# A change to a kernel

A Trainium2 kernel in raw Bass. Each change is traced through the code before it is run; then its result is given, and at the end why.

## The inputs

The reference program's inputs, by name, type and shape:

~~~text
L0_attn_x: float32 [4, 1024, 128]
L0_attn_W_qkv: float32 [128, 384]
L0_attn_b_qkv: float32 [384]
L0_attn_W_out: float32 [128, 128]
L0_attn_b_out: float32 [128]
L0_ffn_W_exp: float32 [128, 512]
L0_ffn_b_exp: float32 [512]
L0_ffn_up_weights: float32 [9, 256, 2, 2]
L0_ffn_up_bias: float32 [512]
L0_ffn_down_weights: float32 [9, 256, 2, 2]
L0_ffn_W_con: float32 [512, 128]
L0_ffn_b_con: float32 [128]
L0_ffn_down_bias: float32 [128]
~~~

## The kernel

This version passes the check below.

~~~python
import math
from contextlib import ExitStack
import numpy as np
import concourse.bass as bass
from concourse import mybir
FP32 = mybir.dt.float32
BF16 = mybir.dt.bfloat16
ALU = mybir.AluOpType
ACT = mybir.ActivationFunctionType
AX = mybir.AxisListType
P = 128
B, N, E = 4, 1024, 128
H = 16
D = E // H
HG = 4
NG = H // HG
GROUPS = B * NG
KT = N // P
TILES = B * KT
QH = N // 2
QT = QH // P
UNITS = GROUPS * 2
PARTS = 3
PROD = PARTS * PARTS * D
ROWS = PROD + PARTS
VW = D + 1
HID = 512
HC = HID // P
STAGES = int(math.log2(HID))
EPS = 1e-5
ROT = (0, 1, 7)
MW = 96
LEAD = 10
STEPS = KT
TB = 512
BT = TB // P
BLOCKS = B * N // TB
def attention_ffn_kernel(nc, x, w_qkv, b_qkv, w_out, b_out, w_exp, b_exp, up_w, up_b, down_w,
                         w_con, b_con, down_b, out):
    q_dram = nc.dram_tensor("q_parts", (GROUPS, PARTS, D * HG, N), BF16, kind="Internal").ap()
    k_dram = nc.dram_tensor("k_parts", (GROUPS, PARTS, D * HG, N), BF16, kind="Internal").ap()
    v_dram = nc.dram_tensor("v_ones", (GROUPS, P, KT * HG * VW), FP32, kind="Internal").ap()
    o_dram = nc.dram_tensor("o_sums", (GROUPS, 2, HG * VW, QH), FP32, kind="Internal").ap()
    ctx = ExitStack()
    with ctx:
        def sb(name, shape, dt=FP32):
            return ctx.enter_context(nc.sbuf_tensor(name, shape, dt))
        def sem(name):
            return ctx.enter_context(nc.semaphore(name))
        wqkv = sb("wqkv", [P, 3 * E])
        wqk = sb("wqk", [P, 2, E])
        brow = sb("brow", [1, 3 * E])
        brow_qk = sb("brow_qk", [1, 2, E])
        bqk = sb("bqk", [P, 2])
        bv = sb("bv", [P, E])
        wout = sb("wout", [P, E])
        bout = sb("bout", [P, E])
        wexp = sb("wexp", [P, HID])
        wcon = sb("wcon", [P, HC, E])
        bexp = sb("bexp", [1, HID])
        upb = sb("upb", [1, HID])
        bcon = sb("bcon", [P, E])
        bdown = sb("bdown", [P, E])
        bffn = sb("bffn", [P, E])
        ident = sb("ident", [P, P])
        ident_bf = sb("ident_bf", [P, P], BF16)
        one = sb("one", [1, 1])
        neghalf = sb("neghalf", [P, KT])
        eps_c = sb("eps_c", [P, KT])
        carrier = sb("carrier", [P, 1])
        first_use = sb("first_use", [1, 1])
        wst = sb("wst", [P, 2, 4 * HID // 2])
        up_y = sb("up_y", [P, 2, HID])
        dn_y = sb("dn_y", [P, 2, HID])
        row_y = sb("row_y", [1, 2, HID])
        bf_t = sb("bf_t", [P, 2, HID])
        wdn = sb("wdn", [P, HC, E])
        bup = sb("bup", [P, HC])
        x_all = sb("x_all", [P, TILES, E])
        stats = sb("stats", [P, KT, 6])
        mv = sb("mv", [P, 2, KT, 2])
        veps = sb("veps", [P, KT])
        rstd = sb("rstd", [P, 2, KT])
        qx = sb("qx", [P, 2, 2, HG, QH], BF16)
        kx = sb("kx", [P, 2, HG, N], BF16)
        vg = sb("vg", [P, 2, KT, HG, VW])
        pr = sb("pr", [P, 4, 2, QH])
        mx = sb("mx", [P, 2, HG * QT, 2])
        negm = sb("negm", [P, HG * QT])
        mres = sb("mres", [P, HG * QT])
        mparts = sb("mparts", [P, MW], BF16)
        mrow = sb("mrow", [PARTS * HG * QT, P], BF16)
        xn = sb("xn", [P, KT, E])
        xt = sb("xt", [P, 2, N])
        qkf = sb("qkf", [P, 2, N])
        qkr = sb("qkr", [P, 2, N])
        osb = qkr[:, :, :].rearrange("p w (c t) -> p (w c) t", t=QH)
        qkp = sb("qkp", [P, 2, PARTS, 2, N], BF16)
        vst = sb("vst", [P, 2, NG, KT, HG, VW])
        o_in = sb("o_in", [2 * HG * VW, 2, 2, TB])
        rec = sb("rec", [P, BT * H])
        att = xn[:, 0:BT, :]
        att_t = xt[:, 0, 0:TB]
        yb = xn[:, BT:2 * BT, :]
        y2 = sb("y2", [P, BT, E])
        x1n = sb("x1n", [P, BT, E])
        x1t = sb("x1t", [P, TB])
        st3 = sb("st3", [P, 3, BT, 6])
        mv3 = sb("mv3", [P, 3, BT, 2])
        ve3 = sb("ve3", [P, 3, BT])
        nm3 = sb("nm3", [P, 3, BT])
        rs3 = sb("rs3", [P, 3, BT])
        nb3 = sb("nb3", [P, 3, BT])
        zeros = sb("zeros", [P, 2, BT])
        gt = qkf[:, :, :].rearrange("p w (c t) -> p (w c) t", t=TB)
        ps = ctx.enter_context(nc.psum_tensor("ps", [P, 8, 512], FP32))
        w_attn_loaded = sem("w_attn_loaded")
        w_ffn_loaded = sem("w_ffn_loaded")
        w_out_loaded = sem("w_out_loaded")
        x_loaded = [sem(f"x_loaded{b}") for b in range(B)]
        consts_ready = sem("consts_ready")
        ones_cleared = sem("ones_cleared")
        perm_ready = sem("perm_ready")
        setup_mm = sem("setup_mm")
        setup_copied = sem("setup_copied")
        stats_ready = sem("stats_ready")
        mv_ready = sem("mv_ready")
        veps_ready = sem("veps_ready")
        rstd_ready = sem("rstd_ready")
        xn_ready = sem("xn_ready")
        xt_mm = sem("xt_mm")
        xt_ready = sem("xt_ready")
        qk_mm = sem("qk_mm")
        v_mm = sem("v_mm")
        qkf_ready = sem("qkf_ready")
        v_copied = sem("v_copied")
        part1_ready = sem("part1_ready")
        res1_ready = sem("res1_ready")
        part2_ready = sem("part2_ready")
        part3_ready = sem("part3_ready")
        parts_stored = [sem(f"parts_stored{s}") for s in range(2)]
        kq_loaded = [sem(f"kq_loaded{s}") for s in range(2)]
        v_loaded = [sem(f"v_loaded{s}") for s in range(2)]
        max_scores = sem("max_scores")
        max_read = sem("max_read")
        mchain = sem("mchain")
        m_rows_loaded = sem("m_rows_loaded")
        exp_scores = sem("exp_scores")
        exp_done = sem("exp_done")
        pv_done = sem("pv_done")
        o_bank_free = sem("o_bank_free")
        o_stored = [sem(f"o_stored{s}") for s in range(2)]
        bf_loaded = [sem(f"bf_loaded{s}") for s in range(2)]
        bf_step = sem("bf_step")
        ffn_mm = sem("ffn_mm")
        ffn_w_ready = sem("ffn_w_ready")
        o_in_loaded = [sem(f"o_in_loaded{s}") for s in range(2)]
        o_tr = sem("o_tr")
        rec_ready = sem("rec_ready")
        att_ready = sem("att_ready")
        att_tr = sem("att_tr")
        att_t_ready = sem("att_t_ready")
        y_mm = sem("y_mm")
        y_read = sem("y_read")
        st_ready = sem("st_ready")
        mv_pair = sem("mv_pair")
        pool_pair = sem("pool_pair")
        rs_pair = sem("rs_pair")
        y_normed = sem("y_normed")
        x1_ready = sem("x1_ready")
        x1n_ready = sem("x1n_ready")
        x1_tr = sem("x1_tr")
        x1t_ready = sem("x1t_ready")
        h_mm = sem("h_mm")
        gelu_done = sem("gelu_done")
        y2_mm = sem("y2_mm")
        y2_read = sem("y2_read")
        st_out = sem("st_out")
        mv_out = sem("mv_out")
        pool_out = sem("pool_out")
        rs_out = sem("rs_out")
        y2_normed = sem("y2_normed")
        res_ready = sem("res_ready")
        vones_ready = sem("vones_ready")
        lnc_ready = sem("lnc_ready")
        res_stored = [sem(f"res_stored{s}") for s in range(2)]
        block = ctx.enter_context(nc.Block())
        N_ATTN_W, N_FFN_W = 3, 6
        STORES = 2 * PARTS + 1
        KQ = 16 * (2 * PARTS + PARTS * PARTS)
        MROW = 16 * PARTS
        OST = 16 * HG
        CH = 5
        STEP_IT = 4 * STEPS
        TURNS = UNITS * STEPS // STEP_IT
        TURN_FILLS = 4 * (4 * STEPS + 1)
        assert TURN_FILLS % len(ROT) == 0
        BF_STEPS = 3 * 3 * STAGES + 2
        HBANK = (2, 3, 4, 6)
        def fill_of(c, k):
            return 4 * c + k + (max(c - 2, 0) // STEPS)
        def fill_of_m(u, last=False):
            return fill_of(u * STEPS + STEPS - 1, 3) + 1 + (0 if last else 8)
        @block.sync
        def _(sp):
            for b in range(B):
                sp.dma_start(x_all[:, b * KT:(b + 1) * KT, :],
                             x[b].rearrange("(t p) e -> p t e", p=P)).then_inc(x_loaded[b], 16)
                if b == 0:
                    sp.dma_start(wqkv[:, :], w_qkv).then_inc(w_attn_loaded, 16)
                    sp.dma_start(brow[:, :], b_qkv.rearrange("(o n) -> o n", o=1)).then_inc(w_attn_loaded, 16)
                    sp.dma_start(bv[:, :], b_qkv[2 * E:].partition_broadcast(P)).then_inc(w_attn_loaded, 16)
            sp.dma_start(wout[:, :], w_out).then_inc(w_out_loaded, 16)
            sp.dma_start(bout[:, :], b_out.partition_broadcast(P)).then_inc(w_out_loaded, 16)
            def load_group(slot, group):
                for j in range(PARTS):
                    r = j * PARTS * D
                    for half in range(2):
                        sp.dma_start(qx[r:r + PARTS * D, slot, half, :, :],
                                     q_dram[bass.ds(group, 1), :, :, half * QH:(half + 1) * QH]
                                     .rearrange("o i (e h) t -> (o i e) h t", h=HG)).then_inc(kq_loaded[slot], 16)
                    for i in range(PARTS):
                        sp.dma_start(kx[r + i * D:r + (i + 1) * D, slot].rearrange("r h t -> r (h t)"),
                                     k_dram[bass.ds(group, 1), j].rearrange("o (e h) t -> (o e) (h t)", h=HG)
                                     ).then_inc(kq_loaded[slot], 16)
            def load_v(slot, group):
                sp.dma_start(vg[:, slot].rearrange("p t h c -> p (t h c)"),
                             v_dram[bass.ds(group, 1)].rearrange("o p f -> (o p) f")).then_inc(v_loaded[slot], 16)
            def load_m_rows(turn, du, last=False):
                sp.wait_ge(max_read, turn * TURN_FILLS + fill_of_m(du, last) + 1)
                slot, half = (du // 2) % 2, du % 2
                for i in range(PARTS):
                    sp.dma_start(qx[PROD + i:PROD + i + 1, slot, half, :, :].rearrange("o h t -> o (h t)"),
                                 mrow[i * HG * QT:(i + 1) * HG * QT, :]).then_inc(m_rows_loaded, 16)
            def store_o(turn, du):
                half = du % 2
                sp.wait_ge(o_bank_free, turn * 4 + du + 2)
                for h in range(HG):
                    sp.dma_start(o_dram[bass.ds(turn * 2 + du // 2, 1), half, h * VW:(h + 1) * VW, :]
                                 .rearrange("o c t -> (o c) t"),
                                 osb[32 * h:32 * h + VW, du, :]).then_inc(o_stored[half], 16)
            def load_o(bt, half):
                for j in range(2):
                    sp.dma_start(o_in[:, half, j, :],
                                 o_dram[bass.ds(bt * NG + 2 * j, 2), half, :, :]).then_inc(o_in_loaded[half], 16)
            def store_res(bt, half):
                sp.wait_ge(res_ready, bt * 2 + half + 1)
                sp.dma_start(out[bass.ds(bt, 1), half * TB:(half + 1) * TB, :]
                             .rearrange("o (t p) e -> p (o t) e", p=P),
                             x_all[:, bass.ds((bt * 2 + half) * BT, BT), :]
                             ).then_inc(res_stored[half], 16)
            def turn_dmas(turn, last):
                load_m_rows(turn, 1)
                store_o(turn, 0)
                load_m_rows(turn, 2)
                if not last:
                    sp.wait_ge(exp_scores, turn * 2 * STEP_IT + STEP_IT)
                    load_group(0, turn * 2 + 2)
                store_o(turn, 1)
                if not last:
                    sp.wait_ge(pv_done, turn * STEP_IT + STEP_IT // 2)
                    load_v(0, turn * 2 + 2)
                load_m_rows(turn, 3, last)
                if last:
                    for t in (2, 3):
                        sp.wait_ge(o_tr, t - 1)
                        load_o(t // 2, t % 2)
                store_o(turn, 2)
                if not last:
                    load_m_rows(turn, 4)
                    sp.wait_ge(exp_scores, turn * 2 * STEP_IT + 2 * STEP_IT)
                    load_group(1, turn * 2 + 3)
                store_o(turn, 3)
                if not last:
                    sp.wait_ge(pv_done, turn * STEP_IT + STEP_IT)
                    load_v(1, turn * 2 + 3)
            def store_parts(b):
                s = b % 2
                for i, ready in enumerate((part1_ready, part2_ready, part3_ready)):
                    for w, dst in ((0, q_dram), (1, k_dram)):
                        sp.wait_ge(ready, 2 * b + w + 1)
                        sp.dma_start(dst[b * NG:(b + 1) * NG, i, :, :], qkp[:, s, i, w, :]
                                     ).then_inc(parts_stored[s], 16)
                    if i == 0:
                        sp.wait_ge(v_copied, b + 1)
                        sp.dma_start(v_dram[b * NG:(b + 1) * NG, :, :].rearrange("g p f -> p g f"),
                                     vst[:, s].rearrange("p g t h c -> p g (t h c)")).then_inc(parts_stored[s], 16)
            store_parts(0)
            store_parts(1)
            sp.wait_ge(ones_cleared, 1)
            sp.wait_ge(parts_stored[0], 16 * STORES)
            for slot in range(2):
                load_group(slot, slot)
                load_v(slot, slot)
            store_parts(2)
            store_parts(3)
            for s in range(2):
                sp.wait_ge(parts_stored[s], 16 * STORES * (B // 2))
            load_m_rows(0, 0)
            with sp.Fori(0, TURNS - 1) as turn:
                turn_dmas(turn, False)
            for half in range(2):
                sp.wait_ge(o_stored[half], OST * 3 * NG)
                load_o(0, half)
            turn_dmas(TURNS - 1, True)
            for t in (4, 5):
                sp.wait_ge(o_tr, t - 1)
                load_o(t // 2, t % 2)
            for half in range(2):
                sp.wait_ge(o_stored[half], OST * GROUPS)
            for t in (6, 7):
                sp.wait_ge(o_tr, t - 1)
                load_o(t // 2, t % 2)
                store_res(0, t % 2)
            with sp.Fori(1, B) as bt:
                for half in range(2):
                    store_res(bt, half)
            for half in range(2):
                sp.wait_ge(res_stored[half], 16 * B)
        @block.gpsimd
        def _(pool):
            nc.gpsimd.memset(ident[:, :], 0.0).then_inc(consts_ready, 1)
            nc.gpsimd.memset(ident_bf[:, :], 0.0).then_inc(consts_ready, 1)
            nc.gpsimd.memset(one[:, :], 1.0).then_inc(consts_ready, 1)
            nc.gpsimd.memset(neghalf[:, :], -0.5).then_inc(consts_ready, 1)
            nc.gpsimd.memset(eps_c[:, :], EPS).then_inc(consts_ready, 1)
            nc.gpsimd.memset(mparts[:, PARTS * HG * QT:], 0.0).then_inc(consts_ready, 1)
            pool.wait_ge(consts_ready, 6)
            nc.gpsimd.memset(mv3[:, :, :, :].rearrange("p n t c -> p (n t c)"), 1.0).then_inc(lnc_ready, 1)
            nc.gpsimd.memset(zeros[:, :, :], 0.0).then_inc(lnc_ready, 1)
            for m in (ident, ident_bf):
                nc.gpsimd.affine_select(out=m[:, :], in_=m[:, :], compare_op=ALU.not_equal, fill=1.0,
                                        base=0, pattern=[[-1, P]], channel_multiplier=1).then_inc(consts_ready, 1)
            def batch_rstd(b):
                pool.wait_ge(mv_ready, b + 1)
                nc.gpsimd.tensor_tensor(veps[:, :], mv[:, b % 2, :, 1], eps_c[:, :], ALU.add).then_inc(veps_ready, 1)
                pool.wait_ge(veps_ready, b + 1)
                if b > 1:
                    pool.wait_ge(xn_ready, b - 1)
                nc.gpsimd.tensor_tensor(rstd[:, b % 2, :], veps[:, :], neghalf[:, :], ALU.pow).then_inc(rstd_ready, 1)
            batch_rstd(0)
            nc.gpsimd.memset(vst[:, :, :, :, :, :].rearrange("p s g t h c -> p (s g t h c)"),
                             math.sqrt(E)).then_inc(vones_ready, 1)
            pool.wait_ge(vones_ready, 1)
            batch_rstd(1)
            pool.wait_ge(rstd_ready, 2)
            nc.gpsimd.memset(kx[64:96, :, :, :].rearrange("p s h t -> p (s h t)"), 1.0).then_inc(ones_cleared, 1)
            pool.wait_ge(ones_cleared, 1)
            for b in range(B):
                if b + 2 < B:
                    batch_rstd(b + 2)
                for w in range(2):
                    pool.wait_ge(part2_ready, 2 * b + w + 1)
                    if b > 0 or w > 0:
                        pool.wait_ge(part3_ready, 2 * b + w)
                    nc.gpsimd.tensor_tensor(qkp[:, b % 2, 2, w, :], qkr[:, w, :], qkp[:, b % 2, 1, w, :],
                                            ALU.subtract).then_inc(part3_ready, 1)
            steps = [0]
            def then(ins):
                ins.then_inc(bf_step, 1)
                steps[0] += 1
                pool.wait_ge(bf_step, steps[0])
            def butterfly(y_in, y_out, w, stride, rows, transposed):
                nb = HID // (2 * stride)
                y = y_in.rearrange("p (n r j) -> p n r j", r=2, j=stride)
                wv = w.rearrange("p (n j c) -> p n c j", j=stride, c=4)
                shape = [rows, nb, 2, stride]
                for r in range(2):
                    c = slice(2 * r, 2 * r + 2) if transposed else slice(r, r + 3, 2)
                    then(nc.gpsimd.tensor_tensor(
                        bf_t[0:rows, r, :].rearrange("p (n o j) -> p n o j", o=2, j=stride),
                        y[:, :, r:r + 1, :].to_broadcast(shape), wv[:, :, c, :], ALU.mult))
                then(nc.gpsimd.tensor_tensor(y_out, bf_t[0:rows, 0, :], bf_t[0:rows, 1, :], ALU.add))
            def load_stage(n):
                w, stage = (up_w, n) if n < STAGES else (down_w, 2 * STAGES - 1 - n)
                pool.dma_start(wst[:, n % 2, :],
                               w[stage].rearrange("k o i -> (k o i)").partition_broadcast(P)
                               ).then_inc(bf_loaded[n % 2], 16)
            load_stage(0)
            load_stage(1)
            pool.wait_ge(w_ffn_loaded, 16 * N_FFN_W)
            pool.wait_ge(setup_copied, 2)
            for n in range(2 * STAGES):
                pool.wait_ge(bf_loaded[n % 2], 16 * (n // 2 + 1))
                w = wst[:, n % 2, :]
                k = n % STAGES
                if n < STAGES:
                    butterfly(wexp[:, :] if k == 0 else up_y[:, (k + 1) % 2, :], up_y[:, k % 2, :], w,
                              2 ** k, P, False)
                    butterfly(bexp[:, :] if k == 0 else row_y[:, (k + 1) % 2, :], row_y[:, k % 2, :], w[0:1, :],
                              2 ** k, 1, False)
                else:
                    butterfly(dn_y[:, (k + 1) % 2, :], dn_y[:, k % 2, :], w, 2 ** (STAGES - 1 - k), P, True)
                if n + 2 < 2 * STAGES:
                    load_stage(n + 2)
            then(nc.gpsimd.tensor_tensor(row_y[:, 1, :], row_y[:, 0, :], upb[:, :], ALU.add))
            then(nc.gpsimd.tensor_tensor(bffn[:, :], bcon[:, :], bdown[:, :], ALU.add))
            assert steps[0] == BF_STEPS
            pool.wait_ge(lnc_ready, 2)
            def scales(norms, n, ready, local, done, used, value):
                rows = len(range(*norms.indices(3)))
                pool.wait_ge(ready, n + 1)
                nc.gpsimd.tensor_tensor(ve3[:, norms, :], mv3[:, norms, :, 1],
                                        eps_c[:, 0:rows * BT].rearrange("p (r t) -> p r t", t=BT),
                                        ALU.add).then_inc(local, 1)
                nc.gpsimd.tensor_tensor(nm3[:, norms, :], zeros[:, 0:rows, :], mv3[:, norms, :, 0],
                                        ALU.subtract).then_inc(local, 1)
                pool.wait_ge(local, n * 3 + 2)
                if used is not None:
                    pool.wait_ge(used, value)
                nc.gpsimd.tensor_tensor(rs3[:, norms, :], ve3[:, norms, :],
                                        neghalf[:, 0:rows * BT].rearrange("p (r t) -> p r t", t=BT),
                                        ALU.pow).then_inc(local, 1)
                pool.wait_ge(local, n * 3 + 3)
                nc.gpsimd.tensor_tensor(nb3[:, norms, :], nm3[:, norms, :], rs3[:, norms, :],
                                        ALU.mult).then_inc(done, 1)
            def add_x(t, y, ready, done):
                pool.wait_ge(ready, t + 1)
                nc.gpsimd.tensor_tensor(x_all[:, bass.ds(t * BT, BT), :], x_all[:, bass.ds(t * BT, BT), :], y,
                                        ALU.add).then_inc(done, 1)
            def turn_pool(k, front, pair, back, first=False, last=False):
                if pair:
                    scales(slice(0, 2), k + 2, mv_pair, pool_pair, rs_pair, None if first else x1n_ready,
                           None if first else k + 1)
                if front:
                    add_x(k + 2, yb[:, :, :], y_normed, x1_ready)
                if back:
                    scales(slice(2, 3), k - 1, mv_out, pool_out, rs_out, None, 0)
                    if not last:
                        add_x(k - 1, y2[:, :, :], y2_normed, res_ready)
            turn_pool(-2, True, True, False, first=True)
            turn_pool(-1, True, True, False, first=True)
            turn_pool(0, True, True, False)
            with pool.Fori(1, BLOCKS - 2) as k:
                turn_pool(k, True, True, True)
            turn_pool(BLOCKS - 2, False, True, True)
            turn_pool(BLOCKS - 1, False, False, True)
            turn_pool(BLOCKS, False, False, True, last=True)
        @block.scalar
        def _(act):
            act.dma_start(wexp[:, :], w_exp).then_inc(w_ffn_loaded, 16)
            act.dma_start(wcon[:, :, :], w_con.rearrange("(c p) e -> p c e", p=P)).then_inc(w_ffn_loaded, 16)
            act.dma_start(bexp[:, :], b_exp.rearrange("(o n) -> o n", o=1)).then_inc(w_ffn_loaded, 16)
            act.dma_start(upb[:, :], up_b.rearrange("(o n) -> o n", o=1)).then_inc(w_ffn_loaded, 16)
            act.dma_start(bcon[:, :], b_con.partition_broadcast(P)).then_inc(w_ffn_loaded, 16)
            act.dma_start(bdown[:, :], down_b.partition_broadcast(P)).then_inc(w_ffn_loaded, 16)
            act.wait_ge(consts_ready, 8)
            nc.scalar.copy(first_use[:, :], one[:, :])
            def copy_xt(b):
                for k in range(2):
                    act.wait_ge(xt_mm, 2 * b + k + 1)
                    nc.scalar.copy(xt[:, b % 2, k * 512:(k + 1) * 512], ps[:, k, :]).then_inc(xt_ready, 1)
            def add_bias(b, w):
                act.wait_ge(qk_mm, 2 * b + w + 1)
                if b > 0:
                    act.wait_ge(res1_ready, 2 * b + w - 1)
                nc.scalar.activation(qkf[:, w, :].rearrange("p (k n) -> p k n", k=2),
                                     ps[:, 2 + 2 * w:4 + 2 * w, :], ACT.Identity,
                                     bias=bqk[:, w:w + 1]).then_inc(qkf_ready, 1)
            def part1(b, w):
                act.wait_ge(qkf_ready, 2 * b + w + 1)
                if b > 1:
                    act.wait_ge(parts_stored[b % 2], 16 * STORES * (b // 2))
                nc.scalar.copy(qkp[:, b % 2, 0, w, :], qkf[:, w, :]).then_inc(part1_ready, 1)
            def part2(b, w):
                act.wait_ge(res1_ready, 2 * b + w + 1)
                nc.scalar.copy(qkp[:, b % 2, 1, w, :], qkr[:, w, :]).then_inc(part2_ready, 1)
            copy_xt(0)
            act.wait_ge(setup_copied, 1)
            for b in range(B):
                add_bias(b, 0)
                part1(b, 0)
                add_bias(b, 1)
                if b + 1 < B:
                    copy_xt(b + 1)
                part1(b, 1)
                part2(b, 0)
                part2(b, 1)
            act.wait_ge(setup_mm, 2)
            nc.scalar.copy(dn_y[:, 1, :], ps[:, 0, :]).then_inc(setup_copied, 1)
            def copy_o(turn, du):
                act.wait_ge(pv_done, turn * STEP_IT + STEPS * (du + 1))
                if du == 3:
                    act.wait_ge(o_stored[0], turn * (2 * OST) + 2 * OST)
                    act.wait_ge(o_stored[1], turn * (2 * OST) + OST)
                nc.scalar.copy(osb[:, du, :], ps[:, 6, :]).then_inc(o_bank_free, 1)
            def weights(turn):
                for s in range(STEP_IT):
                    if s % STEPS == 1 and s > 1:
                        copy_o(turn, s // STEPS - 1)
                    for j in range(2):
                        n = 2 * s + j
                        act.wait_ge(exp_scores, turn * 2 * STEP_IT + n + 1)
                        if j == 0 and s > 1:
                            act.wait_ge(pv_done, turn * STEP_IT + s - 1)
                        nc.scalar.activation(pr[:, n % 4, :, :], ps[:, 2 + 2 * j:4 + 2 * j, :],
                                             ACT.Exp).then_inc(exp_done, 1)
                copy_o(turn, 3)
            act.wait_ge(o_bank_free, 1)
            with act.Fori(0, TURNS - 1) as turn:
                weights(turn)
            weights(TURNS - 1)
            act.wait_ge(ffn_w_ready, 2)
            def copy_x1(t):
                act.wait_ge(x1_tr, t + 1)
                nc.scalar.copy(x1t[:, :], ps[:, 7, :]).then_inc(x1t_ready, 1)
            def gelu(t, c):
                act.wait_ge(h_mm, t * HC + c + 1)
                nc.scalar.activation(gt[:, c, :], ps[:, HBANK[c], :], ACT.Gelu,
                                     bias=bup[:, c:c + 1]).then_inc(gelu_done, 1)
            def copy_att(t):
                act.wait_ge(att_tr, t + 1)
                nc.scalar.copy(att_t[:, :], ps[:, 7, :]).then_inc(att_t_ready, 1)
            def norm0(k):
                act.wait_ge(rs_pair, k + 3)
                for tt in range(BT):
                    last = nc.scalar.activation(x1n[:, tt, :], x_all[:, bass.ds((k + 1) * BT + tt, 1), :]
                                                .rearrange("p o e -> p (o e)"), ACT.Identity,
                                                bias=nb3[:, 0, tt:tt + 1], scale=rs3[:, 0, tt:tt + 1])
                last.then_inc(x1n_ready, 1)
            def norm2(t):
                act.wait_ge(rs_out, t + 1)
                for tt in range(BT):
                    last = nc.scalar.activation(y2[:, tt, :], y2[:, tt, :], ACT.Identity,
                                                bias=nb3[:, 2, tt:tt + 1], scale=rs3[:, 2, tt:tt + 1])
                last.then_inc(y2_normed, 1)
            def turn_act(k, front, mid, ffn, back):
                if ffn:
                    for c in range(HC):
                        gelu(k, c)
                if front:
                    copy_att(k + 3)
                if mid:
                    norm0(k)
                    copy_x1(k + 1)
                if back:
                    norm2(k - 1)
            copy_x1(0)
            turn_act(0, True, True, True, False)
            with act.Fori(1, BLOCKS - 3) as k:
                turn_act(k, True, True, True, True)
            for k in range(BLOCKS - 3, BLOCKS):
                turn_act(k, False, k + 1 < BLOCKS, k < BLOCKS, True)
        @block.vector
        def _(dve):
            def batch_stats(b):
                dve.wait_ge(x_loaded[b], 16)
                for t in range(KT):
                    last = nc.vector.bn_stats(stats[:, t, :], x_all[:, b * KT + t, :])
                last.then_inc(stats_ready, 1)
                dve.wait_ge(stats_ready, b + 1)
                for t in range(KT):
                    last = nc.vector.bn_aggr(mv[:, b % 2, t, :], stats[:, t, :])
                last.then_inc(mv_ready, 1)
            def batch_xn(b):
                dve.wait_ge(rstd_ready, b + 1)
                dve.wait_ge(mv_ready, b + 1)
                if b > 0:
                    dve.wait_ge(xt_mm, 2 * b)
                for t in range(KT):
                    last = nc.vector.tensor_scalar(xn[:, t, :], x_all[:, b * KT + t, :], mv[:, b % 2, t, 0:1],
                                                   rstd[:, b % 2, t:t + 1], ALU.subtract, ALU.mult)
                last.then_inc(xn_ready, 1)
            batch_stats(0)
            dve.wait_ge(w_attn_loaded, 16 * N_ATTN_W)
            for w in range(2):
                nc.vector.tensor_copy(wqk[:, w, :].rearrange("p (g e h) -> p g e h", e=D, h=HG),
                                      wqkv[:, w * E:(w + 1) * E].rearrange("p (g h e) -> p g e h", e=D, h=HG)
                                      ).then_inc(perm_ready, 1)
                nc.vector.tensor_copy(brow_qk[:, w, :].rearrange("p (g e h) -> p g e h", e=D, h=HG),
                                      brow[:, w * E:(w + 1) * E].rearrange("p (g h e) -> p g e h", e=D, h=HG)
                                      ).then_inc(perm_ready, 1)
            batch_xn(0)
            dve.wait_ge(setup_mm, 1)
            nc.vector.tensor_copy(bqk[:, :], ps[:, 7, 0:2]).then_inc(setup_copied, 1)
            batch_stats(1)
            batch_xn(1)
            def residual(b, w):
                dve.wait_ge(part1_ready, 2 * b + w + 1)
                if b > 0:
                    dve.wait_ge(part2_ready, 2 * b + w - 1)
                    dve.wait_ge(part3_ready, 2 * b + w - 1)
                nc.vector.tensor_tensor(qkr[:, w, :], qkf[:, w, :], qkp[:, b % 2, 0, w, :],
                                        ALU.subtract).then_inc(res1_ready, 1)
            dve.wait_ge(vones_ready, 1)
            for b in range(B):
                s = b % 2
                residual(b, 0)
                if b + 2 < B:
                    batch_stats(b + 2)
                residual(b, 1)
                dve.wait_ge(v_mm, b + 1)
                if b > 1:
                    dve.wait_ge(parts_stored[s], 16 * STORES * (b // 2))
                for t in range(KT):
                    last = nc.vector.tensor_tensor(
                        vst[:, s, :, t, :, 0:D],
                        ps[:, 6 + t // 4, (t % 4) * P:(t % 4 + 1) * P].rearrange("p (g h e) -> p g h e", h=HG, e=D),
                        bv[:, :].rearrange("p (g h e) -> p g h e", h=HG, e=D), ALU.add)
                last.then_inc(v_copied, 1)
                if b + 2 < B:
                    batch_xn(b + 2)
            dve.wait_ge(v_copied, B)
            nc.vector.memset(ps[:, 6, :], 0.0).then_inc(o_bank_free, 1)
            def split_maxima(turn, du, step):
                if step == 0:
                    dve.wait_ge(max_read, turn * TURN_FILLS + fill_of(du * STEPS + STEPS - 1, 3) + 1)
                    ins = nc.vector.tensor_reduce(negm[:, :], mx[:, du % 2, :, :], AX.X, ALU.max, negate=True)
                else:
                    dve.wait_ge(mchain, turn * (4 * CH) + du * CH + step)
                if step == 1:
                    ins = nc.vector.tensor_copy(mparts[:, 0:HG * QT], negm[:, :])
                if step == 2:
                    ins = nc.vector.tensor_tensor(mres[:, :], negm[:, :], mparts[:, 0:HG * QT], ALU.subtract)
                if step == 3:
                    ins = nc.vector.tensor_copy(mparts[:, HG * QT:2 * HG * QT], mres[:, :])
                if step == 4:
                    ins = nc.vector.tensor_tensor(mparts[:, 2 * HG * QT:3 * HG * QT], mres[:, :],
                                                  mparts[:, HG * QT:2 * HG * QT], ALU.subtract)
                ins.then_inc(mchain, 1)
            def copy_m(turn, du, last=False):
                n = fill_of_m(du, last)
                dve.wait_ge(max_scores, turn * TURN_FILLS + n + 1)
                nc.vector.tensor_copy(mrow[:, :], ps[:, ROT[n % 3], :].bitcast(BF16)[0:PARTS * HG * QT, 0:P]
                                      ).then_inc(max_read, 1)
            def maxima(turn, c):
                r, u = c % STEPS, c // STEPS
                for k in range(4):
                    n = fill_of(c, k)
                    dve.wait_ge(max_scores, turn * TURN_FILLS + n + 1)
                    col = (r // 2) * QT + (r % 2) * 2 + k // 2
                    nc.vector.tensor_reduce(mx[:, u % 2, col, k % 2:k % 2 + 1], ps[:, ROT[n % 3], :], AX.X,
                                            ALU.max).then_inc(max_read, 1)
                    if c >= STEPS and 4 * r + k < CH:
                        split_maxima(turn, u - 1, 4 * r + k)
                if r == 1 and c > 1:
                    copy_m(turn, u - 1)
            for c in range(LEAD):
                maxima(0, c)
            with dve.Fori(0, TURNS - 1) as turn:
                for s in range(STEP_IT):
                    maxima(turn, s + LEAD)
            for s in range(STEP_IT - LEAD):
                maxima(TURNS - 1, s + LEAD)
            for step in range(CH):
                split_maxima(TURNS - 1, 3, step)
            copy_m(TURNS - 1, 3, True)
            dve.wait_ge(w_out_loaded, 32)
            dve.wait_ge(bf_step, BF_STEPS)
            dve.wait_ge(ffn_mm, 2)
            nc.vector.tensor_copy(wdn[:, :, :].rearrange("p c e -> p (c e)"), ps[:, 7, :]).then_inc(ffn_w_ready, 1)
            nc.vector.tensor_copy(bup[:, :], ps[:, 0, 0:HC]).then_inc(ffn_w_ready, 1)
            def divide(t):
                dve.wait_ge(o_tr, t + 1)
                o = ps[:, 0:2, 0:2 * H * VW].rearrange("p k (t c) -> p k t c", c=VW)
                r = rec[:, :].rearrange("p (k t) -> p k t", k=2)
                nc.vector.reciprocal(r, o[:, :, :, D]).then_inc(rec_ready, 1)
                dve.wait_ge(rec_ready, t + 1)
                nc.vector.tensor_tensor(att.rearrange("p (k t) (h d) -> p k (t h) d", k=2, d=D),
                                        o[:, :, :, 0:D], r.unsqueeze(3).to_broadcast([P, 2, 2 * H, D]),
                                        ALU.mult).then_inc(att_ready, 1)
            def read_y(t, first=False):
                if not first:
                    dve.wait_ge(x1_ready, t)
                dve.wait_ge(y_mm, t + 1)
                nc.vector.tensor_tensor(yb, ps[:, 0, :].rearrange("p (t e) -> p t e", e=E),
                                        bout[:, :].unsqueeze(1).to_broadcast([P, BT, E]), ALU.add
                                        ).then_inc(y_read, 1)
            def pair_stats(k, two, one, div):
                if one:
                    read_y(k + 2, first=not two)
                if two:
                    dve.wait_ge(x1_ready, k + 2)
                    for tt in range(BT):
                        last = nc.vector.bn_stats(st3[:, 0, tt, :], x_all[:, bass.ds((k + 1) * BT + tt, 1), :]
                                                  .rearrange("p o e -> p (o e)"))
                if one:
                    dve.wait_ge(y_read, k + 3)
                    for tt in range(BT):
                        last = nc.vector.bn_stats(st3[:, 1, tt, :], yb[:, tt, :])
                last.then_inc(st_ready, 1)
                if div:
                    divide(k + 3)
                dve.wait_ge(st_ready, k + 3)
                nc.vector.tensor_copy(carrier[:, :], st3[:, 1, 0, 0:1])
                for norm in ((0,) if two else ()) + ((1,) if one else ()):
                    for tt in range(BT):
                        last = nc.vector.bn_aggr(mv3[:, norm, tt, :], st3[:, norm, tt, :])
                last.then_inc(mv_pair, 1)
            def norm1(k):
                dve.wait_ge(rs_pair, k + 3)
                for tt in range(BT):
                    last = nc.vector.tensor_scalar(yb[:, tt, :], yb[:, tt, :], mv3[:, 1, tt, 0:1],
                                                   rs3[:, 1, tt:tt + 1], ALU.subtract, ALU.mult)
                last.then_inc(y_normed, 1)
            def out_stats(t, first=False):
                if not first:
                    dve.wait_ge(res_ready, t)
                dve.wait_ge(y2_mm, t + 1)
                nc.vector.tensor_tensor(y2[:, :, :], ps[:, 5, :].rearrange("p (t e) -> p t e", e=E),
                                        bffn[:, :].unsqueeze(1).to_broadcast([P, BT, E]), ALU.add
                                        ).then_inc(y2_read, 1)
                dve.wait_ge(y2_read, t + 1)
                for tt in range(BT):
                    last = nc.vector.bn_stats(st3[:, 2, tt, :], y2[:, tt, :])
                last.then_inc(st_out, 1)
                dve.wait_ge(st_out, t + 1)
                nc.vector.tensor_copy(carrier[:, :], st3[:, 2, 0, 0:1])
                for tt in range(BT):
                    last = nc.vector.bn_aggr(mv3[:, 2, tt, :], st3[:, 2, tt, :])
                last.then_inc(mv_out, 1)
            def copy_att(t):
                dve.wait_ge(att_tr, t + 1)
                nc.vector.tensor_copy(att_t, ps[:, 7, :]).then_inc(att_t_ready, 1)
            divide(0)
            copy_att(0)
            pair_stats(-2, False, True, True)
            copy_att(1)
            norm1(-2)
            pair_stats(-1, True, True, True)
            copy_att(2)
            for tt in range(BT):
                if tt == 0:
                    dve.wait_ge(rs_pair, 2)
                last = nc.vector.tensor_scalar(x1n[:, tt, :], x_all[:, tt, :], mv3[:, 0, tt, 0:1],
                                               rs3[:, 0, tt:tt + 1], ALU.subtract, ALU.mult)
            last.then_inc(x1n_ready, 1)
            norm1(-1)
            def turn_dve(k, div, one, two, back):
                if two:
                    pair_stats(k, two, one, div)
                if back:
                    out_stats(k - 1, first=back == 1)
                if one:
                    norm1(k)
            turn_dve(0, True, True, True, 0)
            turn_dve(1, True, True, True, 1)
            with dve.Fori(2, BLOCKS - 3) as k:
                turn_dve(k, True, True, True, 2)
            for k in range(BLOCKS - 3, BLOCKS + 1):
                turn_dve(k, False, k + 2 < BLOCKS, k + 1 < BLOCKS, 2)
            dve.wait_ge(rs_out, BLOCKS)
            for tt in range(BT):
                last = nc.vector.tensor_scalar(y2[:, tt, :], y2[:, tt, :], mv3[:, 2, tt, 0:1],
                                               rs3[:, 2, tt:tt + 1], ALU.subtract, ALU.mult)
            last.then_inc(y2_normed, 1)
            dve.wait_ge(y2_normed, BLOCKS)
            nc.vector.tensor_tensor(x_all[:, (BLOCKS - 1) * BT:, :], x_all[:, (BLOCKS - 1) * BT:, :], y2[:, :, :],
                                    ALU.add).then_inc(res_ready, 1)
        @block.tensor
        def _(pe):
            pe.wait_ge(perm_ready, 4)
            pe.wait_ge(consts_ready, 8)
            for w in range(2):
                last = nc.tensor.matmul(ps[:, 7, w:w + 1], brow_qk[0:1, w, :], one[:, :], start=True, stop=True)
            last.then_inc(setup_mm, 1)
            def transpose_xn(b):
                pe.wait_ge(xn_ready, b + 1)
                for t in range(KT):
                    last = nc.tensor.transpose(ps[:, t // 4, (t % 4) * P:(t % 4 + 1) * P], xn[:, t, :], ident[:, :])
                    if t % 4 == 3:
                        last.then_inc(xt_mm, 1)
            transpose_xn(0)
            for b in range(B):
                pe.wait_ge(xt_ready, 2 * b + 2)
                for w in range(2):
                    if b > 0:
                        pe.wait_ge(qkf_ready, 2 * b + w - 1)
                    for k in range(2):
                        last = nc.tensor.matmul(ps[:, 2 + 2 * w + k, :], wqk[:, w, :],
                                                xt[:, b % 2, k * 512:(k + 1) * 512], start=True, stop=True)
                    last.then_inc(qk_mm, 1)
                if b + 1 < B:
                    transpose_xn(b + 1)
                if b == 0:
                    pe.wait_ge(setup_copied, 1)
                else:
                    pe.wait_ge(v_copied, b)
                for t in range(KT):
                    last = nc.tensor.matmul(ps[:, 6 + t // 4, (t % 4) * P:(t % 4 + 1) * P],
                                            xt[:, b % 2, t * P:(t + 1) * P], wqkv[:, 2 * E:3 * E],
                                            start=True, stop=True)
                last.then_inc(v_mm, 1)
            pe.wait_ge(w_ffn_loaded, 16 * N_FFN_W)
            for c in range(HC):
                last = nc.tensor.transpose(ps[:, 0, c * P:(c + 1) * P], wcon[:, c, :], ident[:, :])
            last.then_inc(setup_mm, 1)
            pe.wait_ge(setup_copied, 2)
            pe.wait_ge(qkf_ready, 2 * B)
            pe.wait_ge(v_copied, B)
            pe.wait_ge(o_bank_free, 1)
            def transpose_m(turn, du, last=False):
                n = fill_of_m(du, last)
                pe.wait_ge(mchain, turn * (4 * CH) + (du + 1) * CH)
                pe.wait_ge(max_read, turn * TURN_FILLS + n - 2)
                nc.tensor.transpose(ps[:, ROT[n % 3], :].bitcast(BF16)[0:MW, 0:P], mparts[:, :],
                                    ident_bf[:, :]).then_inc(max_scores, 1)
            def max_fill(turn, c, k):
                r, slot, j, half = c % STEPS, (c // (2 * STEPS)) % 2, k // 2, k % 2
                if c % (2 * STEPS) == 0 and k == 0:
                    pe.wait_ge(kq_loaded[slot], (turn + c // STEP_IT + 1) * KQ)
                h, qt, qhalf = r // 2, (r % 2) * 2 + j, (c // STEPS) % 2
                n = fill_of(c, k)
                if n > 2:
                    pe.wait_ge(max_read, turn * TURN_FILLS + n - 2)
                nc.tensor.matmul(ps[:, ROT[n % 3], :], qx[0:PROD, slot, qhalf, h, qt * P:(qt + 1) * P],
                                 kx[0:PROD, slot, h, half * 512:(half + 1) * 512],
                                 start=True, stop=True).then_inc(max_scores, 1)
                if r == 1 and k == 3 and c > 1:
                    transpose_m(turn, c // STEPS - 1)
            def score_pair(turn, s, j):
                slot, half, kt = s // (2 * STEPS), s // STEPS % 2, s % STEPS
                if kt == 0 and j == 0:
                    pe.wait_ge(m_rows_loaded, (turn * 4 + s // STEPS + 1) * MROW)
                if s > 0:
                    pe.wait_ge(exp_done, turn * (2 * STEP_IT) + 2 * s + j - 1)
                for h in range(2):
                    last = nc.tensor.matmul(ps[:, 2 + 2 * j + h, :], kx[0:ROWS, slot, 2 * j + h, kt * P:(kt + 1) * P],
                                            qx[0:ROWS, slot, half, 2 * j + h, :],
                                            start=True, stop=True)
                last.then_inc(exp_scores, 1)
            def weigh_v(turn, s):
                slot, kt = s // (2 * STEPS), s % STEPS
                pe.wait_ge(exp_done, turn * (2 * STEP_IT) + 2 * s + 2)
                if s % (2 * STEPS) == 0:
                    pe.wait_ge(v_loaded[slot], (turn + 1) * 16)
                if kt == 0:
                    pe.wait_ge(o_bank_free, turn * 4 + s // STEPS + 1)
                for h in range(HG):
                    last = nc.tensor.matmul(ps[32 * h:32 * h + VW, 6, :], vg[:, slot, kt, h, :],
                                            pr[:, 2 * (s % 2) + h // 2, h % 2, :],
                                            start=(kt == 0), stop=(kt == STEPS - 1))
                last.then_inc(pv_done, 1)
            def turn_pe(turn, last_turn):
                for s in range(STEP_IT):
                    ahead = not last_turn or s + LEAD < STEP_IT
                    end = s == STEP_IT - 1
                    def maxima(k):
                        if ahead:
                            max_fill(turn, s + LEAD, k)
                    score_pair(turn, s, 0)
                    maxima(0)
                    score_pair(turn, s, 1)
                    if not end:
                        maxima(1)
                        if s > 0:
                            weigh_v(turn, s - 1)
                        maxima(2)
                        maxima(3)
                    else:
                        weigh_v(turn, s - 1)
                        maxima(1)
                        maxima(2)
                        maxima(3)
                        weigh_v(turn, s)
                    if last_turn and s + LEAD == STEP_IT:
                        transpose_m(turn, 3, True)
                    if last_turn:
                        beside_attention(s - (STEP_IT - LEAD + 1))
            def feedforward_weights():
                pe.wait_ge(w_out_loaded, 32)
                pe.wait_ge(bf_step, BF_STEPS)
                pe.wait_ge(max_read, TURN_FILLS * TURNS)
                for c in range(HC):
                    last = nc.tensor.transpose(ps[:, 7, c * P:(c + 1) * P], dn_y[:, 0, c * P:(c + 1) * P],
                                               ident[:, :])
                last.then_inc(ffn_mm, 1)
                for c in range(HC):
                    last = nc.tensor.matmul(ps[:, 0, c:c + 1], row_y[0:1, 1, c * P:(c + 1) * P], one[:, :],
                                            start=True, stop=True)
                last.then_inc(ffn_mm, 1)
            def untranspose(t, slot, use, first=False):
                pe.wait_ge(o_in_loaded[slot], (use + 1) * 32)
                if first:
                    pe.wait_ge(ffn_w_ready, 2)
                else:
                    pe.wait_ge(y_read, t)
                rows = 2 * HG * VW
                for tt in range(BT):
                    for j in range(2):
                        c = (tt % 2) * 2 * rows + j * rows
                        last = nc.tensor.transpose(ps[:, tt // 2, c:c + rows], o_in[:, slot, j, tt * P:(tt + 1) * P],
                                                   ident[0:rows, 0:rows])
                last.then_inc(o_tr, 1)
            def transpose_att(t):
                pe.wait_ge(att_ready, t + 1)
                for tt in range(BT):
                    last = nc.tensor.transpose(ps[:, 7, tt * P:(tt + 1) * P], att[:, tt, :], ident[:, :])
                last.then_inc(att_tr, 1)
            def project_out(t):
                pe.wait_ge(att_t_ready, t + 1)
                for tt in range(BT):
                    last = nc.tensor.matmul(ps[:, 0, tt * P:(tt + 1) * P], att_t[:, tt * P:(tt + 1) * P], wout[:, :],
                                            start=True, stop=True)
                last.then_inc(y_mm, 1)
            def beside_attention(n):
                if n == 0:
                    feedforward_weights()
                elif 1 <= n <= 9 and n % 3 == 1:
                    t = n // 3
                    untranspose(t, t % 2, t // 2, first=t == 0)
                elif 1 <= n <= 9 and n % 3 == 2:
                    transpose_att(n // 3)
                elif 1 <= n < 9:
                    project_out(n // 3 - 1)
            for c in range(LEAD):
                for k in range(4):
                    max_fill(0, c, k)
            with pe.Fori(0, TURNS - 1) as turn:
                turn_pe(turn, False)
            turn_pe(TURNS - 1, True)
            project_out(2)
            pe.wait_ge(exp_done, 2 * STEP_IT * TURNS)
            pe.wait_ge(o_bank_free, UNITS + 1)
            def transpose_x1(t):
                pe.wait_ge(x1n_ready, t + 1)
                for tt in range(BT):
                    last = nc.tensor.transpose(ps[:, 7, tt * P:(tt + 1) * P], x1n[:, tt, :], ident[:, :])
                last.then_inc(x1_tr, 1)
            def hidden(t, c):
                if c == 0:
                    pe.wait_ge(x1t_ready, t + 1)
                nc.tensor.matmul(ps[:, HBANK[c], :], up_y[:, 0, c * P:(c + 1) * P], x1t[:, :],
                                 start=True, stop=True).then_inc(h_mm, 1)
            def contract(t, tt):
                for c in range(HC):
                    last = nc.tensor.matmul(ps[:, 5, tt * P:(tt + 1) * P], gt[:, c, tt * P:(tt + 1) * P],
                                            wdn[:, c, :], start=(c == 0), stop=(c == HC - 1))
                return last
            def turn_pe_ffn(k, front, slot, use, first=False, last=False):
                hidden(k, 0)
                hidden(k, 1)
                if front:
                    untranspose(k + 3, slot, use)
                hidden(k, 2)
                hidden(k, 3)
                if front:
                    transpose_att(k + 3)
                pe.wait_ge(gelu_done, k * HC + HC)
                if not first:
                    pe.wait_ge(y2_read, k)
                contract(k, 0)
                contract(k, 1)
                if front:
                    project_out(k + 3)
                contract(k, 2)
                if not last:
                    transpose_x1(k + 1)
                contract(k, 3).then_inc(y2_mm, 1)
            transpose_x1(0)
            turn_pe_ffn(0, True, 1, 1, first=True)
            with pe.Fori(0, (BLOCKS - 4) // 2) as i:
                turn_pe_ffn(i * 2 + 1, True, 0, i + 2)
                turn_pe_ffn(i * 2 + 2, True, 1, i + 2)
            for k in range(BLOCKS - 3, BLOCKS):
                turn_pe_ffn(k, False, 0, 0, last=k == BLOCKS - 1)
    return nc
NAMES = ["L0_attn_x", "L0_attn_W_qkv", "L0_attn_b_qkv", "L0_attn_W_out", "L0_attn_b_out", "L0_ffn_W_exp",
         "L0_ffn_b_exp", "L0_ffn_up_weights", "L0_ffn_up_bias", "L0_ffn_down_weights", "L0_ffn_W_con",
         "L0_ffn_b_con", "L0_ffn_down_bias"]
def kernel(**inputs):
    import concourse.bacc as bacc
    from concourse.bass_utils import run_bass_kernel_spmd
    nc = bacc.Bacc("TRN2", target_bir_lowering=False, num_devices=1)
    arrays, args = {}, []
    for name in NAMES:
        a = np.ascontiguousarray(inputs[name])
        arrays[name] = a
        args.append(nc.dram_tensor(name, a.shape, mybir.dt.from_np(a.dtype), kind="ExternalInput").ap())
    out = nc.dram_tensor("out", (B, N, E), FP32, kind="ExternalOutput").ap()
    attention_ffn_kernel(nc, *args, out)
    got = run_bass_kernel_spmd(nc, [arrays], core_ids=[0])
    return got.results[0]["out"]
~~~

## The check

Each version is built for the chip and then run in the instruction-level simulator with its race detector on. The run must end, and the outputs must be finite and agree with the reference within bounds. A version can fail by a data race, a semaphore race, a deadlock, NaN or inf, wrong values, a read of memory that it has not written, or a refusal by the build. The simulator fills memory that was never written with NaN and refuses most reads of bytes that still belong to an earlier tile.

## Change 1, to the kernel above

~~~diff
--- before.py
+++ after.py
@@ -30,7 +30,7 @@
 EPS = 1e-5
 ROT = (0, 1, 7)
 MW = 96
-LEAD = 10
+LEAD = 9
 STEPS = KT
 TB = 512
 BT = TB // P
~~~

### Trace

1. The diff has one hunk: `LEAD` goes from 10 to 9. It reaches `maxima(0, c)` in the vector prologue, `max_fill(0, c, k)` in the tensor prologue, and `s + LEAD` in both loops. It also reaches `range(STEP_IT - LEAD)`, `ahead`, the test `s + LEAD == STEP_IT`, and the argument of `beside_attention`. Touched are PSUM banks 0, 1 and 7, the tiles `mx`, `negm`, `mparts` and `mrow`, and the semaphores `max_scores`, `max_read`, `mchain` and `m_rows_loaded`. `fill_of` and `fill_of_m` do not use `LEAD`.

2. Constants: STEPS = 8, STEP_IT = 32, UNITS = 32, TURNS = 8, TURN_FILLS = 4 * 33 = 132. MROW = 48 and CH = 5.

3. Does the fill numbering still join between turns? A turn now covers c = 9..40. `fill_of(40, 3)` = 160 + 3 + 38 // 8 = 167. The next turn starts at 132 + `fill_of(9, 0)` = 132 + 36 = 168. The numbering is contiguous, and 132 is a multiple of 3, so the bank rotation holds too.

4. Where do the transposes of the maxima fall? `if r == 1 and k == 3 and c > 1` fires at c = 9, 17, 25, 33, 41. Unit 0 is c = 9, and `fill_of_m(0)` = `fill_of(7, 3)` + 1 + 8 = 40. With LEAD 10 the prologue ran c = 0..9 and so issued fill 40. With LEAD 9 it runs c = 0..8, fills 0..35, and the transpose of unit 0 moves into the turn body at s = 0.

5. Vector side: the prologue runs `maxima(0, c)` for c = 0..8, so `max_read` can reach 36. At c = 8, `split_maxima(0, 0, 0..3)` runs, bringing `mchain` to 4. Step 4 and `copy_m(turn, 0)` belong to c = 9, now at s = 0 of the loop. There the engine waits for `max_scores` >= 37, which only the tensor engine's fill 36 can supply.

6. Tensor side at turn 0, s = 0. The first call is `score_pair(turn, s, 0)`, ahead of `maxima(0)`. With kt = 0 and j = 0 it executes `pe.wait_ge(m_rows_loaded, (turn * 4 + s // STEPS + 1) * MROW)`, that is >= 48. Fill 36 comes after this wait in the same instruction stream. Who raises `m_rows_loaded` to 48?

7. Only `load_m_rows` increments it, by 16 for each of three DMAs. The first call is `load_m_rows(0, 0)` on the sync queue, before its loop. It first waits on `max_read, turn * TURN_FILLS + fill_of_m(du, last) + 1`, which is 0 + 40 + 1 = 41. No other call sits ahead of it, and the later ones are behind it in program order.

8. Closing the circle: sync needs `max_read` 41. The vector engine has given 36 and needs fill 36 to continue. The tensor engine holds fill 36 behind its wait for `m_rows_loaded` 48, and that needs the sync DMA. Can anything slip past? The Trainium skill's tensor engine page lets the queue pull weight loads ahead of in-flight matmuls, but matmuls stay in program order. A matmul behind an unmet semaphore wait does not run, so no schedule breaks the cycle.

9. Does anything earlier fail? The prologue fills c = 0..8 use slot 0 of `qx` and `kx`, guarded by `kq_loaded[0]` >= KQ at c = 0; c = 8 selects `qhalf` 1 of the same slot, covered by the full count. Bank reuse waits `max_read` >= n - 2, as each fill's bank was last used at n - 3. The scalar engine passes `o_bank_free` >= 1, then waits for `exp_scores` >= 1, which the blocked `score_pair` would give. GpSimd finishes the butterfly stages and stops in `scales`, waiting for `mv_pair`. Nothing here races or reads an unwritten tile.

10. Other places, briefly. In the last turn `beside_attention(s - 24)` reaches only n = 7 at s = 31, where n = 8 (`transpose_att(2)`) was reached before. The later `project_out(2)` would then wait for `att_t_ready` >= 3 with the third `att_tr` never given, a second stall. It lies behind the first.

11. Allocation sizes and operand shapes are unchanged, and the one assert on TURN_FILLS does not involve `LEAD`, so a refusal on rules or space is unlikely. The forecast ranks the cycle of steps 6 to 8 first: tensor waits for `m_rows_loaded` 48, sync for `max_read` 41, vector for `max_scores` 37. It is certain on every schedule, at the first step of turn 0, and should show as a deadlock.

Verdict before the run: it deadlocks (chance of passing: 2 in 100).

### Result

The version deadlocked.

~~~text
DeadlockException: Deadlock detected!
simulate(): machine quiescent with 23 timeline(s) still parked — deadlock:
  core 0 I-154: parked on SemWait { wait: SyncWait { sync_type: semaphore, id: 134, ant_name: Some("max_read"), wait_mode: sem_ge_imm, wait_value: Some(41), wait_reg: None }, receive_overhead_ns: 0 }
  core 0 I-1944: parked on SemWait { wait: SyncWait { sync_type: semaphore, id: 133, ant_name: Some("max_scores"), wait_mode: sem_ge_reg, wait_value: None, wait_reg: Some("DVE_tmp_1941") }, receive_overhead_ns: 7 }
  core 0 I-3312: parked on SemWait { wait: SyncWait { sync_type: semaphore, id: 136, ant_name: Some("m_rows_loaded"), wait_mode: sem_ge_reg, wait_value: None, wait_reg: Some("PE_tmp_3309") }, receive_overhead_ns: 29 }
  core 0 I-754: parked on SemWait { wait: SyncWait { sync_type: semaphore, id: 158, ant_name: Some("mv_pair"), wait_mode: sem_ge_imm, wait_value: Some(1), wait_reg: None }, receive_overhead_ns: 35 }
[cut]
~~~

## Trying a fix

Steps 6 to 8 found this cycle: `max_read` 41 belongs to I-154, while I-1944 and I-3312 print only registers for `max_scores` and `m_rows_loaded`. Fills due at a unit's first step must precede its row wait. Step 10's missing `transpose_att(2)` needs mending too.

~~~diff
--- before.py
+++ after.py
@@ -836,7 +836,9 @@
                     ahead = not last_turn or s + LEAD < STEP_IT
                     end = s == STEP_IT - 1
-                    def maxima(k):
-                        if ahead:
+                    def maxima(k, due=s % STEPS != 0):
+                        if ahead and due:
                             max_fill(turn, s + LEAD, k)
+                    for k in range(4):
+                        maxima(k, s % STEPS == 0)
                     score_pair(turn, s, 0)
                     maxima(0)
@@ -857,5 +859,5 @@
                         transpose_m(turn, 3, True)
                     if last_turn:
-                        beside_attention(s - (STEP_IT - LEAD + 1))
+                        beside_attention(s - (STEP_IT - LEAD))
             def feedforward_weights():
                 pe.wait_ge(w_out_loaded, 32)
~~~

At s = 0, 8, 16 and 24 the four fills and the transpose now precede `score_pair`, so vector and sync can finish the row load. Fill order and bank rotation stay. The previous unit's row wait still precedes the next transpose, which protects `mrow`. In the last turn n runs from 0 at s = 23 to 8 at s = 31, and `feedforward_weights` follows the last transpose directly, guarded by `max_read`. An overlooked cross-turn wait is the main risk. Chance of passing: 91 in 100.

The patched version passed the check.

The pass bears out the reordering and the new offset together; the offset alone is not proven, and the patched version was not run on a chip. The patch cures the fault and keeps `LEAD = 9`, giving up the interleaving of fills with scores at those steps. "At s = 0, 8, 16 and 24 the four fills" is false in the last turn: at s = 24 none remain. Moving each transpose to r = 0 would be another place; it was not tried, and `fill_of`, `fill_of_m`, the place of `copy_m` and the split would all have to change.

## Why change 1 failed

The deciding rule comes from the code: every fill that a row load needs must be issued before the tensor engine waits for those rows. Before the change, the prologue's c = 9 issued the last of those fills for unit 0, the transpose included, ahead of the first row wait. A chip would hang too, because the semaphore waits are unsatisfiable; the Trainium skill's page on debugging hangs names that as a usual cause. The chip run itself is not run.

The trace in hindsight. The forecast was right, and steps 6 to 8 decided it. Step 4 is false in "fires at c = 9, 17, 25, 33, 41": with `LEAD = 9` a turn covers c = 9..40, so 41 is not reached; the transposes fire at 9, 17, 25 and 33. In the last turn c ends at 31, so this test fires at 9, 17 and 25, and `transpose_m(turn, 3, True)` at s = 23 issues the fourth. This does not touch the cycle. Step 10's second stall holds in the code: n ends at 31 - 24 = 7, so `transpose_att(2)` is lost. The failing run stopped earlier and did not show it. The patched version does not have it, because n runs to 31 - 23 = 8.

To carry over. When a change shortens the prologue of a software pipeline, compare the count that the first consumer's load waits for with what the prologue issues, and check whether the rest sits behind that consumer's wait on the same engine. Check also the last trip of any work list indexed from the same constant.
